# A change to a kernel

A Trainium2 kernel in raw Bass. Each change is traced through the code before it is run; then its result is given, and at the end why.

## The inputs

The reference program's inputs, by name, type and shape:

~~~text
x: float32 [4, 512, 256]
ctx_1024: float32 [4, 512, 256]
itok_BxS2_4_31999: int32 [4, 512]
ctxb_2048x64: float32 [4, 512, 64]
mask_1xS2_bf0: bool [1, 512]
L0_xattn_m_norm_w: float32 [256]
L0_xattn_in_proj_w: float32 [256, 1288]
L0_xattn_conv_w: float32 [768, 4]
L0_xattn_conv_b: float32 [768]
L0_xattn_dt_bias: float32 [8]
L0_xattn_A_log: float32 [8]
L0_xattn_D_skip: float32 [8]
L0_xattn_gnorm_w: float32 [512]
L0_xattn_out_proj_w: float32 [512, 256]
L0_xattn_ca_ln_w: float32 [256]
L0_xattn_ca_ln_b: float32 [256]
L0_xattn_Wq: float32 [256, 256]
L0_xattn_Wk: float32 [256, 256]
L0_xattn_Wv: float32 [256, 256]
L0_xattn_Wo: float32 [256, 256]
L1_xattn_W_q: float32 [256, 128]
L1_xattn_W_k: float32 [256, 128]
L1_xattn_W_v: float32 [256, 128]
L1_xattn_W_o: float32 [128, 256]
L1_xattn_w1: float32 [256, 256]
L1_xattn_b1: float32 [256]
L1_xattn_w2: float32 [256, 256]
L1_xattn_b2: float32 [256]
L2_xattn_q_norm_g: float32 [256]
L2_xattn_q_norm_b: float32 [256]
L2_xattn_kv_norm_g: float32 [256]
L2_xattn_kv_norm_b: float32 [256]
L2_xattn_Wq: float32 [256, 256]
L2_xattn_Wk: float32 [256, 256]
L2_xattn_Wv: float32 [256, 256]
L2_xattn_Wo: float32 [256, 256]
L2_xattn_bo: float32 [256]
L3_xattn_A: float32 [64, 64]
L3_xattn_Bmat: float32 [256, 64]
L3_xattn_Cmat: float32 [64, 256]
L3_xattn_W_in: float32 [256, 256]
L3_xattn_b_in: float32 [256]
L3_xattn_W_qkv: float32 [768, 256]
L3_xattn_b_qkv: float32 [768]
L3_xattn_W_o: float32 [256, 256]
L3_xattn_b_o: float32 [256]
L3_xattn_W_prog: float32 [256, 64]
L3_xattn_b_prog: float32 [256]
L3_xattn_g1: float32 [256]
L3_xattn_beta1: float32 [256]
L3_xattn_g2: float32 [256]
L3_xattn_beta2: float32 [256]
~~~

## The kernel

This version passes the check below. Parts that the changes do not touch are left out, as marked.

~~~python
from contextlib import ExitStack
import numpy as np
import concourse.bass as bass
from concourse import mybir
F32 = mybir.dt.float32
BF16 = mybir.dt.bfloat16
I32 = mybir.dt.int32
ALU = mybir.AluOpType
ACT = mybir.ActivationFunctionType
AX = mybir.AxisListType.X
P = 128
NB = 4
T = 512
D = 256
KD = D // P
# ... lines 16 to 21 stand in the diff
NST = 128
HM = 8
HP = DI // HM
XBC = DI + 2 * NST
XG = XBC // P
# ... lines 27 to 49 left out
QUADS = [(G, q) for G, (c, li, b) in enumerate(STAGES) for q in range(LAYERS[li].quads)]
NQ = len(QUADS)
TURN = NQ // NCH
FIRST_QUAD = [min(i for i, (g, _) in enumerate(QUADS) if g == G) for G in range(NS)]
OCTETS = [(G, w) for G, (c, li, b) in enumerate(STAGES) for w in range(LAYERS[li].quads // 2)]
OCTET_AT = {gw: o for o, gw in enumerate(OCTETS)}
# ... lines 56 to 66 left out
def pack_plan():
    sizes = [
        ("ident", P), ("neghalf", 1), ("inv512", 1),
        ("kvg2", KD), ("kvb2", KD), ("g31", KD), ("b31", KD), ("bk3", KD),
        ("mnorm", KD), ("gnorm", 4), ("convw", XG * CONV), ("convb", XG), ("dtb", HM), ("alog", HM), ("dskip", HM),
# ... lines 72 to 88 left out
PLAN, NPACK = pack_plan()
CUTS = [0] + [PLAN[name][0] for name in ("wk0", "wv0", "inw", "wq0")] + [NPACK]
def after_steps(li):
    step = dict(rd=0, rdT=1, on=2, wo=2, add=3)
# ... lines 93 to 95 left out
    step.update(xT=tp + 1, q=tp + 1, qT=tp + 2, u_hT=tp + 2, u_u=tp + 2, u_out=tp + 3)
# ... lines 97 to 101 left out
for _o, (_G, _w) in enumerate(OCTETS):
# ... lines 103 to 114 left out
def build(nc, x, ctx_in, probs, maskf, pack, kd, vd, out):
    with ExitStack() as stack:
# ... lines 117 to 119 left out
        def sem(name):
            if name not in sems:
                sems[name] = stack.enter_context(nc.semaphore(name))
            return sems[name]
        W = sb("W", [P, NPACK])
        def w(name, parts=None):
            a, n = PLAN[name]
            v = W[:, a:a + n]
            return v if parts is None else v.rearrange("p (k n) -> p k n", k=parts)
# ... lines 129 to 131 left out
        def wide(ap, n):
            return ap.unsqueeze(2).to_broadcast([P, ap.shape[1], n])
# ... lines 134 to 147 left out
        negA = sb("negA", [P, HM])
# ... lines 149 to 167 left out
        keep = UTraw[:, 12 * NT * HM:12 * NT * HM + T]
# ... lines 169 to 172 left out
        xc = [a1.take(XG * T).rearrange("p (g t) -> p g t", g=XG) for _ in range(NB)]
# ... lines 174 to 184 left out
        dts = UTraw[:, 0:12 * NT * HM].rearrange("p (i a h) -> p i a h", i=12, a=NT)
        Hst = SSraw[:, :].rearrange("p (b n) -> p b n", b=NB)
        a2 = Carve(arena[:, rest:17920])
        class Room:
            def __init__(self, at, seg, i):
                self.y, self.y2, self.xdt, self.zt, self.xr, self.xw, uT = (at.take(DI) for _ in range(7))
                self.uT = uT.rearrange("p (k n) -> p k n", k=4)
                self.seg = seg.rearrange("p (h n) -> p h n", h=HM)
                self.BG = sb(f"BG{i}", [P, 2, P])
                self.st = sb(f"stm{i}", [P, 4])
        seg0 = a2.take(HM * P)
        seg1 = a2.take(HM * P)
        rooms = [Room(Carve(W[:, PLAN["wk0"][0]:PLAN["wprog3"][0]]), seg0, 0), Room(a2, seg1, 1)]
        dAm = sb("dAm", [P, HM, P])
        dec = sb("dec", [P, 3, NT, HM])
# ... lines 200 to 216 left out
        ps = stack.enter_context(nc.psum_tensor("ps", [P, 8, 512], F32))
        bank = [[ps[:, 4 * s + i, :] for i in range(4)] for s in range(2)]
# ... lines 219 to 223 left out
        item = [ps[:, 6, :], ps[:, 7, :]]
        def item_of(k, j):
            b, at = divmod(k, NCH)
            return None if at == 0 else (b, 2 * (at - 1) + j)
        def number(bg):
            return bg[0] * XG + bg[1]
# ... lines 230 to 233 left out
        def first_bank(b):
            return bank[0][(b + 1) % NB]
# ... lines 236 to 248 left out
        def _(sp):
# ... lines 250 to 268 left out
            for k in range(NT):
                b, kt = divmod(k, NCH)
# ... lines 271 to 282 left out
            for G, (c, li, b) in enumerate(STAGES):
# ... lines 284 to 290 left out
            for i in range((NCH - 1) * NB):
                sp.wait_ge(sem("o_row"), i + 1)
                c, b = divmod(i, NB)
# ... lines 294 to 299 left out
        def _(pool):
# ... lines 301 to 304 left out
            pool.memset(ones_b[:, :], 1.0).then_inc(sem("zeroed"), 1)
            for i in range(NF):
                ins = pool.memset(xpad[i][:, 0:CONV - 1], 0.0)
            ins.then_inc(sem("zeroed"), 1)
# ... lines 309 to 316 left out
            def sum_probs():
                pool.wait_ge(sem("pb_in"), 16)
                nc.gpsimd.tensor_tensor(pbs, pb[:, :, 0, :], pb[:, :, 1, :], ALU.add).then_inc(sem("mod_pb"), 1)
                for i in range(2, NCH):
                    pool.wait_ge(sem("mod_pb"), i - 1)
                    nc.gpsimd.tensor_tensor(pbs, pbs, pb[:, :, i, :], ALU.add).then_inc(sem("mod_pb"), 1)
            def gate_root(k):
                t = rooms[k % 2].st
# ... lines 325 to 327 left out
                nc.gpsimd.tensor_scalar(t[:, 1:2], t[:, 0:1], 1.0 / DI, 4.0 * EPS, ALU.mult, ALU.add).then_inc(sem("m2_ve"), 1)
# ... lines 329 to 336 left out
            for k in range(NT):
                if k + 2 < NT:
                    c_root(k + 2)
                if k % NCH == NCH - 1 and k + 1 < NT:
# ... lines 341 to 349 stand in the diff
            pool.wait_ge(sem("m_soft"), 19)
            pool.wait_ge(sem("par1"), 16)
            masked_dA(0)
# ... lines 353 to 366 left out
            pool.memset(UT[:, 0, :], 0.0).then_inc(sem("zeroed"), 1)
# ... lines 368 to 383 left out
        def _(act):
# ... lines 385 to 397 left out
            def ctx_keys(k):
                X, s = side[k % 2], k % 2
                act.wait_ge(sem("c_proj"), 4 * k + 2)
                if k >= 2:
                    act.wait_ge(sem(f"c_st{s}"), 32 * (k // 2))
                nc.scalar.copy(KS[s][:, 3:5, :], X[2][:, 0:D].rearrange("p (g n) -> p g n", g=2))
                for g in range(2):
                    nc.scalar.activation(KS[s][:, 5 + g, :], X[2][:, D + g * P:D + (g + 1) * P],
                                         ACT.Identity, bias=col("bk3", g))
            def ctx_values(k):
                act.wait_ge(sem("c_proj"), 4 * k + 3)
                nc.scalar.copy(VS[k % 2][:, 0:384], side[k % 2][0][:, 0:384]).then_inc(sem("c_act"), 1)
            def keep_xT(b):
                act.wait_ge(sem("xt_tp"), 2 * b + 1)
                if b == 0:
                    act.wait_ge(sem("zeroed"), 2)
                nc.scalar.activation(XT[b][:, 0, :], item[0], ACT.Identity, scale=col("mnorm", 0)).then_inc(sem("xt_act"), 1)
            def keep_item(k, j):
                if item_of(k, j) is None:
                    return
                f = number(item_of(k, j))
                act.wait_ge(sem("m_in"), f + 1)
                if f >= NF:
                    act.wait_ge(sem("m_silu"), f - NF + 1)
                g = f % XG
                nc.scalar.copy(xpad[f % NF][:, CONV - 1:], item[j])
                nc.scalar.activation(acc[f % NF], item[j], ACT.Identity, bias=col("convb", g),
                                     scale=col("convw", g * CONV + CONV - 1)).then_inc(sem("m_fa"), 1)
            def silu(k, j):
                if item_of(k, j) is None:
                    return
                f = number(item_of(k, j))
                b, g = divmod(f, XG)
                act.wait_ge(sem("m_fc"), (f + 1) * (CONV - 1))
                if f == (NB - 1) * XG:
                    act.wait_ge(sem("mask_rows"), 16 * 12)
                nc.scalar.activation(xc[b][:, g, :], acc[f % NF], ACT.Silu).then_inc(sem("m_silu"), 1)
            ctx_ev(0)
            for k in range(NT):
                if k:
                    keep_item(k - 1, 1)
                if k + 1 < NT:
                    ctx_ev(k + 1)
# ... lines 441 to 460 stand in the diff
                act.wait_ge(sem("L0_xtp"), b + 1)
                for kk in range(KD):
                    ins = nc.scalar.activation(first_xT_of[b][:, kk, :], first_bank(b)[:, kk * P:(kk + 1) * P], ACT.Identity,
                                               bias=col("lnb0", kk), scale=col("lng0", kk))
                ins.then_inc(sem("L0_xT"), 1)
            def first_qT(b):
# ... lines 467 to 484 stand in the diff
                    elif k >= 2:
# ... lines 486 to 491 stand in the diff
                        act.wait_ge(sem("m_out"), k - 2)
                    nc.scalar.copy(rooms[(k - 1) % 2].uT.rearrange("p k n -> p (k n)"), bank[(k - 1) % 2][1]).then_inc(sem("m_uT"), 1)
                if k < NT:
                    act.wait_ge(sem("m_xr"), k + 1)
                    for h in range(HM):
# ... lines 497 to 503 stand in the diff
                        for b in FIRST_AT[NT - 2]:
                            first_xT(b)
                        for b in FIRST_AT[NT - 2]:
                            first_qT(b)
                    if k < FT:
                        act.wait_ge(sem("m_xdt"), k + 1)
                    for h in range(HM if k < FT else 0):
                        ins = nc.scalar.activation(r.xw[:, h * HP:(h + 1) * HP], r.xdt[:, h * HP:(h + 1) * HP], ACT.Identity,
                                                   scale=dec[:, 1, k, h:h + 1])
                    if k < FT:
                        ins.then_inc(sem("m_xw"), 1)
# ... lines 515 to 521 stand in the diff
                act.wait_ge(sem("m_utp"), NT)
                act.wait_ge(sem("m_out"), NT - 2)
                nc.scalar.copy(rooms[(NT - 1) % 2].uT.rearrange("p k n -> p (k n)"), bank[(NT - 1) % 2][1]).then_inc(sem("m_uT"), 1)
            def picks():
# ... lines 526 to 605 left out
            def weights_of(Q, a):
# ... lines 607 to 610 left out
                nc.scalar.activation(Pr[:, a, :], ps[:, a, :], ACT.Exp, bias=nmax[:, u % 32:u % 32 + 1],
# ... lines 612 to 667 left out
        def _(dve):
            def mask_parts():
                nc.vector.tensor_scalar(m_tmp[:, 0, :], m_row[:, :].bitcast(I32), -1e9, None, ALU.mult).then_inc(sem("mod_dve"), 1)
# ... lines 671 to 680 left out
            def mod_rows():
                dve.wait_ge(sem("mod_mm"), 2)
                nc.vector.tensor_tensor(cm[S3:, :], item[0][S3:S3 + NB, 0:D], w("bprog3")[S3:S3 + NB, :],
                                        ALU.add).then_inc(sem("mod_dve"), 1)
            own = dict(stats=0, sums=0)
            def norm_stats(kind, n, i, src):
# ... lines 687 to 691 left out
                nc.vector.tensor_scalar(st[i][:, 8:9], st[i][:, 7:8], EPS, None, ALU.add).then_inc(sem(f"{kind}_ve"), 1)
            def norm_rows(kind, n, i, src, dst):
                dve.wait_ge(sem(f"{kind}_rs"), n)
                nc.vector.tensor_scalar(dst, src, st[i][:, 6:7], st[i][:, 9:10], ALU.subtract,
                                        ALU.mult).then_inc(sem(f"{kind}_nrm"), 1)
# ... lines 697 to 703 left out
            def ctx_keys(k):
                X, s, kt = side[k % 2], k % 2, k % NCH
                dve.wait_ge(sem("c_proj"), 4 * k + 1)
                if k >= 2:
                    dve.wait_ge(sem(f"c_st{s}"), 32 * (k // 2))
                nc.vector.tensor_tensor(KS[s][:, 0:2, :], X[1][:, 0:256].rearrange("p (g n) -> p g n", g=2),
                                        keep[:, kt * P:(kt + 1) * P].unsqueeze(1).to_broadcast([P, 2, P]), ALU.mult)
                nc.vector.tensor_copy(KS[s][:, 2, :], X[1][:, 256:384]).then_inc(sem("c_keys"), 1)
            def ctx_values(k):
                X, s = side[k % 2], k % 2
                dve.wait_ge(sem("c_proj"), 4 * k + 4)
                nc.vector.tensor_copy(VS[s][:, 384:640], X[1][:, 0:256])
                dve.wait_ge(sem("c_act"), k + 1)
                if k == 0:
                    dve.wait_ge(sem("par_v"), 16)
                nc.vector.tensor_tensor(VS[s][:, 640:896], X[1][:, 256:512], w("bv3"), ALU.add).then_inc(sem("c_dve"), 1)
            def x_square(k):
                b, c = divmod(k, NCH)
# ... lines 722 to 725 left out
                nc.vector.tensor_tensor_reduce(out=NX[:, c, :], in0=RES[:, c * NB + b, :], in1=RES[:, c * NB + b, :],
                                               scale=1.0, scalar=0.0, op0=ALU.mult, op1=ALU.add,
                                               accum_out=stx[:, 0, b, c:c + 1]).then_inc(sem("x_ss"), 1)
                if c == NCH - 1:
                    dve.wait_ge(sem("x_ss"), k + 1)
                    nc.vector.tensor_scalar(stx[:, 1, b, :], stx[:, 0, b, :], 1.0 / D, EPS, ALU.mult,
                                            ALU.add).then_inc(sem("x_ve"), 1)
            def x_rows(b):
                dve.wait_ge(sem("x_rs"), b + 1)
                for c in range(NCH):
                    ins = nc.vector.tensor_scalar(NX[:, c, :], RES[:, c * NB + b, :], stx[:, 2, b, c:c + 1], None, ALU.mult)
                ins.then_inc(sem("x_nrm"), 1)
            def keep_xT(b):
                dve.wait_ge(sem("xt_tp"), 2 * b + 2)
                nc.vector.tensor_scalar(XT[b][:, 1, :], item[1], col("mnorm", 1), None, ALU.mult).then_inc(sem("xt_dve"), 1)
            def conv(k, j):
                if item_of(k, j) is None:
                    return
                f = number(item_of(k, j))
                g = f % XG
                dve.wait_ge(sem("m_fa"), f + 1)
                for i in range(CONV - 1):
                    if i:
                        dve.wait_ge(sem("m_fc"), f * (CONV - 1) + i)
                    nc.vector.scalar_tensor_tensor(acc[f % NF], xpad[f % NF][:, i:i + T], col("convw", g * CONV + i),
                                                   acc[f % NF], ALU.mult, ALU.add).then_inc(sem("m_fc"), 1)
            def out_weights():
                dve.wait_ge(sem("par1"), 16)
                for k in range(4):
                    ins = nc.vector.tensor_scalar(w("outw", 4)[:, k, :], w("outw", 4)[:, k, :], col("gnorm", k), None, ALU.mult)
                ins.then_inc(sem("weights"), 1)
            def late_weights():
                dve.wait_ge(sem("par_late"), 16)
                nc.vector.tensor_scalar(at2[0:S3, 0:S3], W[0:S3, PLAN["at3"][0]:PLAN["at3"][0] + S3], 0.5, None, ALU.mult)
                nc.vector.tensor_scalar(bq3[:, :], w("bq3"), L3.scale, None, ALU.mult)
                nc.vector.tensor_scalar(half16q[:, :], w("half16"), L1.scale, None, ALU.mult)
                nc.vector.tensor_copy(cm[0:S3, :], W[0:S3, PLAN["cmat3"][0]:PLAN["cmat3"][0] + D]).then_inc(sem("weights"), 1)
            d = lambda k: dts[:, k, :, :]
            def time_steps(b):
                dve.wait_ge(sem("m_dt0"), b + 1)
                ins = nc.vector.tensor_tensor(dts[:, 0, b::NB, :], item[0][:, 0:NCH * HM].rearrange("p (c h) -> p c h", c=NCH),
                                              w("dtb").unsqueeze(1).to_broadcast([P, NCH, HM]), ALU.add)
                ins.then_inc(sem("m_dt"), 1)
            def softplus_front():
                dve.wait_ge(sem("m_dt"), NB)
# ... lines 771 to 777 stand in the diff
                nc.vector.reciprocal(d(9), d(4)).then_inc(sem("m_soft"), 1)
                dve.wait_ge(sem("m_soft"), 5)
                nc.vector.tensor_tensor(d(5), d(3), d(9), ALU.mult).then_inc(sem("m_soft"), 1)
                dve.wait_ge(sem("m_soft"), 6)
# ... lines 782 to 790 stand in the diff
                nc.vector.scalar_tensor_tensor(d(10), d(8), 2.0, d(1), ALU.mult, ALU.add).then_inc(sem("m_soft"), 1)
                dve.wait_ge(sem("m_exp"), 2)
                nc.vector.tensor_scalar(negA[:, :], negA[:, :], -1.0, None, ALU.mult).then_inc(sem("m_exp"), 1)
                dve.wait_ge(sem("m_exp"), 3)
                dve.wait_ge(sem("m_soft"), 18)
                nc.vector.tensor_tensor(d(11), d(10), negA[:, :].unsqueeze(1).to_broadcast([P, NT, HM]),
                                        ALU.mult).then_inc(sem("m_soft"), 1)
# ... lines 798 to 802 left out
            nc.vector.tensor_scalar(keep, keep.bitcast(I32), -1.0, 1.0, ALU.mult, ALU.add)
# ... lines 804 to 806 left out
            dve.wait_ge(sem("zeroed"), 2)
            for k in range(NT):
                b, at = divmod(k, NCH)
                if k == NCH:
                    mod_rows()
                if at == 1:
# ... lines 813 to 819 stand in the diff
                    conv(k - 1, 1)
# ... lines 821 to 830 stand in the diff
                    x_rows(b + 1)
                else:
                    ctx_values(k)
                    if b + 1 < NB:
# ... lines 835 to 850 stand in the diff
                    late_weights()
                if k == NT - 1:
                    first_rows(0)
                    first_rows(1)
                if k < NT:
# ... lines 856 to 861 stand in the diff
                        dve.wait_ge(sem("m_H"), k - 1)
# ... lines 863 to 877 stand in the diff
                    nc.vector.scalar_tensor_tensor(RES[:, k - 1, :], bank[(k - 1) % 2][0][:, 0:D],
                                                   rooms[(k - 1) % 2].st[:, 2:3], RES[:, k - 1, :],
                                                   ALU.mult, ALU.add).then_inc(sem("m_x1"), 1)
                if k == NT - 1:
                    first_stats(2)
                    first_stats(3)
# ... lines 884 to 904 stand in the diff
            def last_sum():
                dve.wait_ge(sem("m2_rs"), NT)
                dve.wait_ge(sem("m_out"), NT)
                nc.vector.scalar_tensor_tensor(RES[:, NT - 1, :], X[0][:, 0:D], q.st[:, 2:3], RES[:, NT - 1, :],
                                               ALU.mult, ALU.add).then_inc(sem("m_x1"), 1)
# ... lines 910 to 917 left out
            def add(dst, src, other, name, n):
                nc.vector.tensor_tensor(dst, src, other, ALU.add).then_inc(sem(name), 1)
                dve.wait_ge(sem(name), n)
            def add_more(dst, src, other):
                own["sums"] += 1
                add(dst, src, other, "row_sum", own["sums"])
            def chain_of(o, b):
# ... lines 925 to 939 left out
                else:
                    nc.vector.tensor_copy(rdw.rearrange("p (h n) -> p h n", h=8), wide(rden[:, :], 32)).then_inc(sem("rdw"), 1)
# ... lines 942 to 944 left out
                if l.dh == 16:
                    nc.vector.tensor_tensor(oT[i][:, wq, :], ov[o % 2][:, 0:P], X[:, D:D + P], ALU.mult).then_inc(sem("on"), 1)
                else:
                    nc.vector.tensor_tensor(oT[i][:, 0:2, :].rearrange("p a n -> p (a n)"), ov[o % 2], X[:, D:],
                                            ALU.mult).then_inc(sem("on"), 1)
# ... lines 950 to 953 left out
                yield step["add"]
                dve.wait_ge(sem(f"{l.name}_op"), n)
                if li == 0:
                    add(row, res, X[:, D:2 * D], "x2", n)
                if li == 1:
                    add(row, row, X[:, D:2 * D], "x3", n)
# ... lines 960 to 966 left out
                if li == 2:
                    nc.vector.tensor_tensor(orows[i], X[:, D:2 * D], w("bo2"), ALU.add).then_inc(sem("L2_pre"), 1)
# ... lines 969 to 977 left out
            def silu_step(c, j):
                n = c * P + j
                dve.wait_ge(sem("r_th"), n + 1)
                nc.vector.scalar_tensor_tensor(R2[0:S3, j + 1, :], th3[:, :], 1.0, psR[0:S3, NB * j:NB * (j + 1)],
                                               ALU.add, ALU.mult).then_inc(sem("r_r"), 1)
                if j == P - 1:
# ... lines 984 to 986 left out
                    nc.vector.scalar_tensor_tensor(SS[0:S3, c * P:(c + 1) * P, :], R2[0:S3, 1:, :], 0.5,
                                                   UT[:, c * P + 1:(c + 1) * P + 1, :], ALU.mult, ALU.add
# ... lines 989 to 1001 left out
            def keep_odd_values(Q):
# ... lines 1003 to 1008 left out
                nc.vector.scalar_tensor_tensor(ov[o % 2][:, 0:P], psT[:, 0:P], col("half16", 1), ov[o % 2][:, 0:P], ALU.mult,
                                               ALU.add).then_inc(sem("u_cv"), 1)
# ... lines 1011 to 1043 left out
            nc.vector.tensor_scalar(R2[0:S3, 0, :], R2[0:S3, 0, :], 0.5, None, ALU.mult).then_inc(sem("e_half"), 1)
            for i in range((NCH - 1) * NB):
                dve.wait_ge(sem("o_mm"), (i | 1) + 1)
                nc.vector.tensor_tensor(RES[:, i, :], RES[:, i, :], early_out(i), ALU.add).then_inc(sem("o_row"), 1)
            dve.wait_ge(sem("e_r"), P)
            nc.vector.tensor_tensor(SS[0:S3, T - P:, :], R2[0:S3, 1:, :], UT[:, T - P + 1:, :], ALU.add).then_inc(sem("e_half"), 1)
            for b in range(NB):
                dve.wait_ge(sem("o_mm"), (NCH - 1) * NB + b + 1)
                row = RES[:, (NCH - 1) * NB + b, :]
                nc.vector.tensor_tensor(row, row, ps[:, b, 0:D], ALU.add).then_inc(sem("o_row"), 1)
        @block.tensor
        def _(pe):
            mm = nc.tensor.matmul
# ... lines 1057 to 1061 left out
            def proj_T(dst, wname, src, n):
                for g in range(n):
                    for kk in range(KD):
                        ins = mm(dst[:, g * P:(g + 1) * P], w(wname, KD)[:, kk, g * P:(g + 1) * P], src[:, kk, :],
                                 start=kk == 0, stop=kk == KD - 1)
                return ins
            def proj(dst, wname, src, n, parts=KD, at_col=0):
                for kk in range(parts):
                    ins = mm(dst, src[:, kk, :], w(wname, parts)[:, kk, at_col:at_col + n], start=kk == 0, stop=kk == parts - 1)
# ... lines 1071 to 1081 left out
            def ctx_keys(k):
                X, s = side[k % 2], k % 2
                pe.wait_ge(sem("c_ev"), k + 1)
                if k >= 2:
                    pe.wait_ge(sem("c_dve"), k - 1)
                if k == 0:
                    pe.wait_ge(sem("par_k"), 16)
                proj_T(X[1][:, 0:256], "wk0", cT[s][0], 2)
                proj_T(X[1][:, 256:384], "wk1", cT[s][0], 1).then_inc(sem("c_proj"), 1)
                proj_T(X[2][:, 0:256], "wk2", cT[s][1], 2)
                proj_T(X[2][:, 256:512], "wk3", cT[s][2], 2).then_inc(sem("c_proj"), 1)
            def ctx_values(k):
                X, s = side[k % 2], k % 2
                if k == 0:
                    pe.wait_ge(sem("par_v"), 16)
                proj(X[0][:, 0:256], "wv0", cT[s][0], 256)
                proj(X[0][:, 256:384], "wv1", cT[s][0], 128).then_inc(sem("c_proj"), 1)
                pe.wait_ge(sem("c_keys"), k + 1)
                proj(X[1][:, 0:256], "wv2", cT[s][1], 256)
                proj(X[1][:, 256:512], "wv3", cT[s][2], 256).then_inc(sem("c_proj"), 1)
            def items(k, j):
                b, at = divmod(k, NCH)
                if at == 0:
                    if k:
                        pe.wait_ge(sem("m_fa"), b * XG + j - 1)
                    if k == NCH and j == 0:
                        pe.wait_ge(sem("mod_dve"), 7)
                    pe.wait_ge(sem("x_nrm"), b + 1)
                    for c in range(NCH):
                        ins = nc.tensor.transpose(item[j][:, c * P:(c + 1) * P], NX[:, c, j * P:(j + 1) * P], ident)
                    ins.then_inc(sem("xt_tp"), 1)
                    return
                f = number(item_of(k, j))
                if at == 1:
                    pe.wait_ge(sem("xt_act"), b + 1)
                    if j or b == 0:
                        pe.wait_ge(sem("par1"), 16)
                    pe.wait_ge(sem("xt_dve"), b + 1)
                else:
                    pe.wait_ge(sem("m_fa"), f - 1)
                    if at == 2 and j == 0:
                        pe.wait_ge(sem("m_dt"), b + 1)
                    if k == 3 and j == 0:
                        pe.wait_ge(sem("mod_pmT"), 1)
                g = f % XG
                for kk in range(KD):
                    ins = mm(item[j], inw[:, kk, DI + g * P:DI + (g + 1) * P], XT[b][:, kk, :], start=kk == 0, stop=kk == KD - 1)
                ins.then_inc(sem("m_in"), 1)
            def time_steps(b):
                pe.wait_ge(sem("m_fa"), b * XG + 1)
                for c in range(NCH):
                    for kk in range(KD):
                        ins = mm(item[0][:, c * HM:(c + 1) * HM], XT[b][:, kk, c * P:(c + 1) * P], inw[:, kk, DI + XBC:],
                                 start=kk == 0, stop=kk == KD - 1)
                ins.then_inc(sem("m_dt0"), 1)
            ctx_turn(0)
# ... lines 1138 to 1147 stand in the diff
                    pe.wait_ge(sem("m_fa"), 3)
                    pe.wait_ge(sem("mod_pb"), NCH - 1)
                    for b in range(NB):
                        ins = mm(item[0][0:S3, b:b + 1], pbs[:, b, :], w("inv512"), start=True, stop=True)
                    ins.then_inc(sem("mod_mm"), 1)
                if k == 3:
                    pe.wait_ge(sem("m_fa"), 5)
                    a = PLAN["wprog3"][0]
# ... lines 1156 to 1166 stand in the diff
                pe.wait_ge(sem("pre_nrm"), b + 1)
                turn(first_bank(b)[:, 0:D], first_nrm[b], KD).then_inc(sem("L0_xtp"), 1)
            def first_q(b):
                pe.wait_ge(sem("L0_xT"), b + 1)
                proj_T(first_bank(b)[:, D:], "wq0", first_xT_of[b], L0.groups).then_inc(sem("L0_q"), 1)
# ... lines 1172 to 1177 stand in the diff
                part = slice(c * P, (c + 1) * P)
                xs = xc[b]
                if k < NT:
                    pe.wait_ge(sem("m_dAm"), k + 1)
                    if k >= 2:
                        pe.wait_ge(sem("m_uT"), k - 1)
                        pe.wait_ge(sem("m_x1"), k - 1)
                        pe.wait_ge(sem("m_H" if k < FT + 2 else "m_zs"), k - 1)
                    for i in range(2):
                        ins = mm(X[1 + i], w("tri_gt"), dAm[:, 4 * i:4 * i + 4, :].rearrange("p h n -> p (h n)"),
                                 start=True, stop=True)
                    ins.then_inc(sem("m_rows"), 1)
                    if k < NB:
# ... lines 1191 to 1202 stand in the diff
                if k < NT:
# ... lines 1204 to 1210 stand in the diff
                    pe.wait_ge(sem("m_xr"), k + 1)
                    for kk in range(KD):
                        ins = mm(X[3], XT[b][:, kk, part], inw[:, kk, 0:DI], start=kk == 0, stop=kk == KD - 1)
                    ins.then_inc(sem("m_z"), 1)
                if k:
                    pe.wait_ge(sem("m_uT"), k)
# ... lines 1217 to 1223 stand in the diff
                        first_q(b)
                    pe.wait_ge(sem("m_zs"), NT - 1)
                if k < NT:
                    pe.wait_ge(sem("m_M"), 2 * k + 2)
                    pe.wait_ge(sem("m_xdt"), k + 1)
                    for h in range(HM):
                        ins = mm(X[2][:, h * HP:(h + 1) * HP], r.seg[:, h, :], r.xdt[:, h * HP:(h + 1) * HP], start=True,
                                 stop=True)
                    ins.then_inc(sem("m_intra"), 1)
                    if k < FT:
                        pe.wait_ge(sem("m_xw"), k + 1)
                        pe.wait_ge(sem("m_zs"), k + 1)
                        mm(X[3], r.BG[:, 0, :], r.xw, start=True, stop=True).then_inc(sem("m_state"), 1)
            pe.wait_ge(sem("m_x1"), NT - 1)
            pe.wait_ge(sem("mask_rows"), 16 * 12)
            for b in FIRST_AT[NT - 1]:
                first_turn(b)
# ... lines 1241 to 1247 stand in the diff
                proj(bank[(NT - 1) % 2][0][:, 0:D], "outw", rooms[(NT - 1) % 2].uT, D, 4).then_inc(sem("m_out"), 1)
            def queries(kind, l, n, b, step, freed=None):
                i = b % 2
                yield step["tp"]
# ... lines 1252 to 1262 left out
            def chain_of(o, b):
# ... lines 1264 to 1271 left out
                elif G < 2:
                    pe.wait_ge(sem("L0_qT"), NB)
                else:
# ... lines 1275 to 1277 left out
                    elif p + 1 < NCH:
# ... lines 1279 to 1308 left out
                for kk in range(KD):
                    ins = mm(X[0:S3, 0:P], w("bmat3", KD)[:, kk, :], hT[i][:, kk, :], start=kk == 0, stop=kk == KD - 1)
                ins.then_inc(sem("u_u"), 1)
                if c + 1 < NCH:
# ... lines 1313 to 1319 stand in the diff
            def last_preload(part):
                a3 = PLAN["at3"][0]
                weight = W[0:S3, a3:a3 + S3]
                at = (NCH - 1) * P
                if part == 0:
                    pe.wait_ge(sem("r_last"), NCH - 1)
                    pe.wait_ge(sem("u_out"), NB * NCH - 1)
                    mm(psR[0:S3, :], weight, UT[:, at:at + P, :].rearrange("p t b -> p (t b)"),
                       start=True, stop=True, skip_group_check=True).then_inc(sem("e_pre"), 1)
                else:
                    pe.wait_ge(sem("u_out"), NB * NCH)
                    mm(psR[0:S3, NB:].rearrange("p (t b) -> p t b", b=NB)[:, :, NB - 1], weight, UT[:, at + 1:at + P, NB - 1],
                       start=False, stop=True, skip_group_check=True)
            def early_outs(h):
                for i in EARLY_OUT.get(h, ()):
                    c, b = divmod(i, NB)
# ... lines 1336 to 1340 left out
                    mm(early_out(i), SS[:, c * P:(c + 1) * P, b], cm[:, :], start=True, stop=True).then_inc(sem("o_mm"), 1)
            def state_step(c, j, by_32=False):
# ... lines 1343 to 1349 left out
                if by_32:
                    for r in range(0, S3, 32):
                        ins = mm(psR[r:r + 32, NB * j:NB * (j + 1)], at2[:, r:r + 32], R2[:, j, :], start=False, stop=True,
                                 skip_group_check=True)
                    ins.then_inc(sem("r_z"), 1)
                else:
                    mm(psR[:, NB * j:NB * (j + 1)], at2[:, :], R2[:, j, :], start=False, stop=True,
                       skip_group_check=True).then_inc(sem("r_z"), 1)
            def scores(Q):
# ... lines 1359 to 1369 left out
                for g in range(4):
                    rows = slice(32 * g, 32 * g + 32)
                    ins = mm(ps[:, g, :], qT[b][rows, q, :], Ks[G % 4][rows, l.key_group(q), :], start=True, stop=l is not L0)
                if l is L0:
                    for g in range(4):
                        rows = slice(32 * g, 32 * g + 3)
                        ins = mm(ps[:, g, :], ones_b[rows, :], m_rows[rows, :], start=False, stop=True)
# ... lines 1377 to 1387 left out
            def values(Q):
# ... lines 1389 to 1395 left out
                for kt in range(NCH):
                    for g in range(4):
                        first = l.key_group(q) * P + 32 * g
                        ins = mm(psT[32 * g:32 * g + 32, 0:P], Vs[G % 4][:, kt, first:first + 32],
# ... lines 1400 to 1437 left out
            for j in range(P):
                if j:
                    pe.wait_ge(sem("e_r"), j)
                mm(psR[0:S3, NB * j:NB * (j + 1)], W[0:S3, a3:a3 + S3], R2[0:S3, j, :], start=False, stop=True,
# ... lines 1442 to 1444 left out
            for b in range(NB):
                mm(ps[:, b, 0:D], SS[:, T - P:, b], cm[:, :], start=True, stop=True).then_inc(sem("o_mm"), 1)
def kernel(**inputs):
# ... lines 1448 to 1500 left out
    for name, (first, n) in PLAN.items():
# ... lines 1502 to 1517 left out
~~~

## The check

Each version is built for the chip and then run in the instruction-level simulator with its race detector on. The run must end, and the outputs must be finite and agree with the reference within bounds. A version can fail by a data race, a semaphore race, a deadlock, NaN or inf, wrong values, a read of memory that it has not written, or a refusal by the build. The simulator fills memory that was never written with NaN and refuses most reads of bytes that still belong to an earlier tile.

## Change 1, to the kernel above

~~~diff
--- before.py
+++ after.py
@@ -16,6 +16,8 @@
 NCH = T // P
 NT = NB * NCH
 FT = (NCH - 1) * NB
+Z_AT = [2 * k - min(k, NB) for k in range(NT + 1)]
+Y_AT = [4 * k - 2 * min(k, NB) for k in range(NT + 1)]
 FIRST_AT = {NT - 2: (0, 1), NT - 1: (2, 3)}
 EPS = 1e-5
 DI = 512
@@ -341,9 +343,6 @@
                     x_root(k // NCH + 1)
                 if k == 0:
                     sum_probs()
-                if k == 4:
-                    pool.wait_ge(sem("mod_mm"), 1)
-                    pool.memset(Hst[:, :, :], 0.0).then_inc(sem("zeroed"), 1)
             def masked_dA(k):
                 nc.gpsimd.tensor_tensor(dAm[:, :, :], w("tri_le").unsqueeze(1).to_broadcast([P, HM, P]),
                                         wide(dts[:, 11, k, :], P), ALU.mult).then_inc(sem("m_dAm"), 1)
@@ -441,20 +440,23 @@
                 if k == 3:
                     act.wait_ge(sem("mod_mm"), 1)
                     nc.scalar.copy(pmT[:, :], item[0][0:S3, 0:NB]).then_inc(sem("mod_pmT"), 1)
-                if k:
-                    silu(k - 1, 0)
-                ctx_keys(k)
-                if k % NCH == 0:
-                    keep_xT(k // NCH)
-                keep_item(k, 0)
-                if k:
-                    silu(k - 1, 1)
-                ctx_values(k)
                 if k == NT - 2:
                     act.wait_ge(sem("m_soft"), 3)
                     nc.scalar.activation(dts[:, 3, :, :], dts[:, 2, :, :], ACT.Exp).then_inc(sem("m_exp"), 1)
                     nc.scalar.activation(negA[:, :], w("alog"), ACT.Exp).then_inc(sem("m_exp"), 1)
-            keep_item(NT - 1, 1)
+                if k:
+                    silu(k - 1, 0)
+                if k == NT - 1:
+                    keep_item(k, 0)
+                    keep_item(k, 1)
+                ctx_keys(k)
+                if k % NCH == 0:
+                    keep_xT(k // NCH)
+                if k < NT - 1:
+                    keep_item(k, 0)
+                if k:
+                    silu(k - 1, 1)
+                ctx_values(k)
             silu(NT - 1, 0)
             silu(NT - 1, 1)
             def first_xT(b):
@@ -467,18 +469,22 @@
                 act.wait_ge(sem("L0_q"), b + 1)
                 nc.scalar.activation(qT[b][:, 0:L0.quads, :].rearrange("p q n -> p (q n)"), first_bank(b)[:, D:2 * D], ACT.Copy,
                                      scale=L0.scale).then_inc(sem("L0_qT"), 1)
-            act.wait_ge(sem("m_decs"), 1)
-            nc.scalar.activation(dec[:, :, :, :].rearrange("p g k n -> p (g k n)"), bank[0][0][:, 0:3 * NT * HM],
-                                 ACT.Exp).then_inc(sem("m_dec"), 1)
+            def decays():
+                act.wait_ge(sem("m_decs"), 1)
+                nc.scalar.activation(dec[:, :, :, :].rearrange("p g k n -> p (g k n)"), item[0][:, 0:3 * NT * HM],
+                                     ACT.Exp).then_inc(sem("m_dec"), 1)
             for k in range(NT):
                 r, X = rooms[k % 2], bank[k % 2]
-                if k < NT:
+                def intra_weights():
                     act.wait_ge(sem("m_rows"), 2 * k + 1)
                     if k >= 2:
                         act.wait_ge(sem("m_intra"), k - 1)
                     for i in range(2):
                         ins = nc.scalar.activation(r.seg[:, 4 * i:4 * i + 4, :].rearrange("p g n -> p (g n)"), X[1 + i], ACT.Exp)
                     ins.then_inc(sem("m_E"), 1)
+                if k < NT:
+                    if k:
+                        intra_weights()
                     act.wait_ge(sem("m_rows"), 2 * k + 2)
                     if 2 <= k < FT + 2:
                         act.wait_ge(sem("m_state"), k - 1)
@@ -486,6 +492,9 @@
                         act.wait_ge(sem("m_intra"), k - 1)
                     nc.scalar.copy(r.BG[:, 0, :], X[0][:, 0:NST])
                     nc.scalar.copy(r.xr, X[3]).then_inc(sem("m_xr"), 1)
+                    if k == 0:
+                        intra_weights()
+                        decays()
                 if k:
                     act.wait_ge(sem("m_utp"), k)
                     if k >= 3:
@@ -497,7 +506,7 @@
                         ins = nc.scalar.activation(r.y2[:, h * HP:(h + 1) * HP], r.xr[:, h * HP:(h + 1) * HP], ACT.Identity,
                                                    scale=col("dskip", h))
                     ins.then_inc(sem("m_xD"), 1)
-                    act.wait_ge(sem("m_z"), 2 * k + 2)
+                    act.wait_ge(sem("m_z"), Z_AT[k + 1])
                     nc.scalar.activation(r.zt, X[3], ACT.Tanh, scale=0.5).then_inc(sem("m_zt"), 1)
                     if k == NT - 1:
                         act.wait_ge(sem("par_late"), 16)
@@ -515,7 +524,7 @@
                     if k == NT - 1:
                         for b in FIRST_AT[k]:
                             first_xT(b)
-                    act.wait_ge(sem("m_y"), 4 * k + 4)
+                    act.wait_ge(sem("m_y"), Y_AT[k + 1])
                     nc.scalar.activation(r.y2, r.y, ACT.Square, accum_out=r.st[:, 0:1]).then_inc(sem("m2_ss"), 1)
             act.wait_ge(sem("weights"), 2)
             def keep_last_uT():
@@ -771,7 +780,7 @@
                 nc.vector.tensor_scalar(d(1), d(0), 0.0, None, ALU.max).then_inc(sem("m_soft"), 2)
                 dve.wait_ge(sem("m_soft"), 2)
                 nc.vector.scalar_tensor_tensor(d(2), d(1), -2.0, d(0), ALU.mult, ALU.add).then_inc(sem("m_soft"), 1)
-            def softplus():
+            def softplus_series():
                 dve.wait_ge(sem("m_exp"), 1)
                 nc.vector.tensor_scalar(d(4), d(3), 2.0, None, ALU.add).then_inc(sem("m_soft"), 1)
                 dve.wait_ge(sem("m_soft"), 4)
@@ -782,9 +791,13 @@
                 nc.vector.tensor_tensor(d(6), d(5), d(5), ALU.mult).then_inc(sem("m_soft"), 1)
                 dve.wait_ge(sem("m_soft"), 7)
                 nc.vector.tensor_scalar(d(7), d(6), 1.0 / 19, None, ALU.mult).then_inc(sem("m_soft"), 1)
-                for n, q in enumerate((17, 15, 13, 11, 9, 7, 5, 3)):
+                series(0, 4)
+            def series(a, b):
+                for n, q in tuple(enumerate((17, 15, 13, 11, 9, 7, 5, 3)))[a:b]:
                     dve.wait_ge(sem("m_soft"), n + 8)
                     nc.vector.scalar_tensor_tensor(d(7), d(7), 1.0 / q, d(6), ALU.add, ALU.mult).then_inc(sem("m_soft"), 1)
+            def softplus():
+                series(4, 8)
                 dve.wait_ge(sem("m_soft"), 16)
                 nc.vector.scalar_tensor_tensor(d(8), d(7), 1.0, d(5), ALU.add, ALU.mult).then_inc(sem("m_soft"), 1)
                 dve.wait_ge(sem("m_soft"), 17)
@@ -813,7 +826,10 @@
                     keep_xT(b)
                 if at == 2:
                     time_steps(b)
-                ctx_keys(k)
+                if k == NT - 2:
+                    softplus_front()
+                if k < NT - 1:
+                    ctx_keys(k)
                 if k + 2 < NT:
                     ctx_norm(k + 2)
                 if k:
@@ -821,10 +837,13 @@
                 if k == 3:
                     mask_parts()
                 if k == NT - 2:
-                    softplus_front()
+                    softplus_series()
                 if k == NT - 1:
                     softplus()
+                    ctx_keys(k)
                 conv(k, 0)
+                if k == NT - 1:
+                    conv(k, 1)
                 if at == NCH - 1 and b + 1 < NB:
                     x_square(NCH * (b + 1) + at)
                     ctx_values(k)
@@ -835,16 +854,13 @@
                         x_square(NCH * (b + 1) + at)
                 if k == NT // 2:
                     out_weights()
-            conv(NT - 1, 1)
-            dve.wait_ge(sem("zeroed"), 3)
-            dve.wait_ge(sem("m_dec"), 1)
             def first_stats(b):
                 norm_stats("pre", b + 1, b % 2, RES[:, b, :])
             def first_rows(b):
                 norm_rows("pre", b + 1, b % 2, RES[:, b, :], first_nrm[b])
             hv = lambda a: a.rearrange("p (h n) -> p h n", h=HM)
             for k in range(NT):
-                r, X, b = rooms[k % 2], bank[k % 2], k % NB
+                r, X, (c, b) = rooms[k % 2], bank[k % 2], divmod(k, NB)
                 if k == 1:
                     dve.wait_ge(sem("m_silu"), NB * XG)
                 if k == NT // 2:
@@ -856,6 +872,8 @@
                     dve.wait_ge(sem("m_xr"), k + 1)
                     nc.vector.tensor_tensor(r.BG[:, 1, :], X[0][:, P:2 * P], w("tri_le"), ALU.mult).then_inc(sem("m_M"), 1)
                     dve.wait_ge(sem("m_M"), 2 * k + 1)
+                    if k == 0:
+                        dve.wait_ge(sem("m_E"), 1)
                     nc.vector.tensor_tensor(r.seg, r.seg, r.BG[:, 1, :].unsqueeze(1).to_broadcast([P, HM, P]),
                                             ALU.mult).then_inc(sem("m_M"), 1)
                     if 2 <= k < FT + 2:
@@ -863,15 +881,19 @@
                     elif k >= 2:
                         dve.wait_ge(sem("m_intra"), k - 1)
                     nc.vector.tensor_tensor(hv(r.xdt), hv(r.xr), wide(dts[:, 10, k, :], HP), ALU.mult).then_inc(sem("m_xdt"), 1)
-                    dve.wait_ge(sem("m_z"), 2 * k + 1)
                     if k >= 2:
                         dve.wait_ge(sem("m_utp"), k - 1)
-                    nc.vector.tensor_tensor(hv(r.y), hv(X[1]), wide(dec[:, 0, k, :], HP), ALU.mult).then_inc(sem("m_y"), 1)
+                    if c:
+                        if k == NB:
+                            dve.wait_ge(sem("m_dec"), 1)
+                        dve.wait_ge(sem("m_z"), Z_AT[k] + 1)
+                        nc.vector.tensor_tensor(hv(r.y), hv(X[1]), wide(dec[:, 0, k, :], HP), ALU.mult).then_inc(sem("m_y"), 1)
                     dve.wait_ge(sem("m_zt"), k + 1)
                     nc.vector.scalar_tensor_tensor(r.zt, r.zt, 1.0, X[3], ALU.add, ALU.mult).then_inc(sem("m_zs"), 1)
-                    dve.wait_ge(sem("m_y"), 4 * k + 1)
                     dve.wait_ge(sem("m_xD"), k + 1)
-                    nc.vector.tensor_tensor(r.y, r.y, r.y2, ALU.add).then_inc(sem("m_y"), 1)
+                    if c:
+                        dve.wait_ge(sem("m_y"), Y_AT[k] + 1)
+                        nc.vector.tensor_tensor(r.y, r.y, r.y2, ALU.add).then_inc(sem("m_y"), 1)
                 if k:
                     dve.wait_ge(sem("m2_rs"), k)
                     dve.wait_ge(sem("m_out"), k)
@@ -884,21 +906,25 @@
                     first_rows(2)
                     first_rows(3)
                 if k < NT:
-                    dve.wait_ge(sem("m_y"), 4 * k + 2)
+                    if c:
+                        dve.wait_ge(sem("m_y"), Y_AT[k] + 2)
                     dve.wait_ge(sem("m_intra"), k + 1)
-                    nc.vector.tensor_tensor(r.y, r.y, X[2], ALU.add).then_inc(sem("m_y"), 1)
-                    dve.wait_ge(sem("m_y"), 4 * k + 3)
+                    nc.vector.tensor_tensor(r.y, r.y if c else r.y2, X[2], ALU.add).then_inc(sem("m_y"), 1)
+                    dve.wait_ge(sem("m_y"), Y_AT[k + 1] - 1)
                     dve.wait_ge(sem("m_zs"), k + 1)
                     nc.vector.tensor_tensor(r.y, r.y, r.zt, ALU.mult).then_inc(sem("m_y"), 1)
-                    if k < FT:
+                    if 0 < c < NCH - 1:
                         dve.wait_ge(sem("m_xw"), k + 1)
                         nc.vector.tensor_tensor(hv(r.xdt), hv(Hst[:, b, :]), wide(dec[:, 2, k, :], HP), ALU.mult).then_inc(sem("m_Hd"), 1)
                     if k == NT - 2:
                         first_stats(0)
                     if k == NT - 2:
                         first_stats(1)
-                    if k < FT:
-                        dve.wait_ge(sem("m_Hd"), k + 1)
+                    if c == 0:
+                        dve.wait_ge(sem("m_state"), k + 1)
+                        nc.vector.tensor_copy(Hst[:, b, :], X[3]).then_inc(sem("m_H"), 1)
+                    elif k < FT:
+                        dve.wait_ge(sem("m_Hd"), k - NB + 1)
                         dve.wait_ge(sem("m_state"), k + 1)
                         nc.vector.tensor_tensor(Hst[:, b, :], r.xdt, X[3], ALU.add).then_inc(sem("m_H"), 1)
             q, X = rooms[(NT - 1) % 2], bank[(NT - 1) % 2]
@@ -1138,10 +1164,15 @@
             for k in range(NT):
                 if k + 1 < NT:
                     ctx_turn(k + 1)
+                if k == NT - 1:
+                    items(k, 0)
+                    items(k, 1)
                 ctx_keys(k)
-                items(k, 0)
+                if k < NT - 1:
+                    items(k, 0)
                 ctx_values(k)
-                items(k, 1)
+                if k < NT - 1:
+                    items(k, 1)
                 if k % NCH == 1:
                     time_steps(k // NCH)
                 if k == 2:
@@ -1156,11 +1187,11 @@
                     mm(item[0][S3:S3 + NB, 0:D], pmT[:, :], W[0:S3, a:a + D], start=True, stop=True).then_inc(sem("mod_mm"), 1)
             pe.wait_ge(sem("c_act"), NT)
             pe.wait_ge(sem("c_dve"), NT - 1)
-            pe.wait_ge(sem("zeroed"), 3)
+            pe.wait_ge(sem("m_fa"), NB * XG - 1)
             pe.wait_ge(sem("weights"), 1)
             pe.wait_ge(sem("m_soft"), 19)
             for q, name in enumerate(("tri_le", "tri_gt", "ones")):
-                ins = mm(bank[0][0][:, q * NT * HM:(q + 1) * NT * HM], w(name), dts[:, 11, :, :].rearrange("p a h -> p (a h)"),
+                ins = mm(item[0][:, q * NT * HM:(q + 1) * NT * HM], w(name), dts[:, 11, :, :].rearrange("p a h -> p (a h)"),
                          start=True, stop=True)
             ins.then_inc(sem("m_decs"), 1)
             def first_turn(b):
@@ -1172,6 +1203,7 @@
             for k in range(NT):
                 r, X = rooms[k % 2], bank[k % 2]
                 if k == 1:
+                    pe.wait_ge(sem("m_dec"), 1)
                     pe.wait_ge(sem("c_dve"), NT)
                     pe.wait_ge(sem("m_fa"), NB * XG)
                 c, b = divmod(min(k, NT - 1), NB)
@@ -1191,12 +1223,10 @@
                         pe.wait_ge(sem("m_silu"), XG * (k + 1))
                     for g in range(4):
                         nc.tensor.transpose(X[3][:, g * P:(g + 1) * P], xs[:, g, part], ident)
-                    if k == 0:
-                        pe.wait_ge(sem("m_dec"), 1)
                     nc.tensor.transpose(X[0][:, 0:P], xs[:, 4, part], ident)
                     mm(X[0][:, P:2 * P], xs[:, 4, part], xs[:, 5, part], start=True, stop=True).then_inc(sem("m_rows"), 1)
                 def turn_last_rows():
-                    pe.wait_ge(sem("m_y"), 4 * k)
+                    pe.wait_ge(sem("m_y"), Y_AT[k])
                     turn(bank[(k - 1) % 2][1], rooms[(k - 1) % 2].y, 4).then_inc(sem("m_utp"), 1)
                 if 0 < k <= FT:
                     turn_last_rows()
@@ -1204,7 +1234,7 @@
                     pe.wait_ge(sem("m_E"), k + 1)
                     if c:
                         pe.wait_ge(sem("m_H"), k - NB + 1)
-                    mm(X[1], xs[:, 5, part], Hst[:, b, :], start=True, stop=True).then_inc(sem("m_z"), 1)
+                        mm(X[1], xs[:, 5, part], Hst[:, b, :], start=True, stop=True).then_inc(sem("m_z"), 1)
                 if k > FT:
                     turn_last_rows()
                 if k < NT:
@@ -1217,7 +1247,7 @@
                     proj(bank[(k - 1) % 2][0][:, 0:D], "outw", rooms[(k - 1) % 2].uT, D, 4).then_inc(sem("m_out"), 1)
                 if k == NT - 1:
                     pe.wait_ge(sem("weights"), 2)
-                    pe.wait_ge(sem("m_y"), 4 * (NT - 2) + 3)
+                    pe.wait_ge(sem("m_y"), Y_AT[NT - 1] - 1)
                     for b in FIRST_AT[NT - 2]:
                         first_turn(b)
                     for b in FIRST_AT[NT - 2]:
@@ -1241,7 +1271,7 @@
             for b in FIRST_AT[NT - 1]:
                 first_q(b)
             def last_turn():
-                pe.wait_ge(sem("m_y"), 4 * NT)
+                pe.wait_ge(sem("m_y"), Y_AT[NT])
                 turn(bank[(NT - 1) % 2][1], rooms[(NT - 1) % 2].y, 4).then_inc(sem("m_utp"), 1)
             def last_out():
                 pe.wait_ge(sem("m_uT"), NT)
@@ -1313,7 +1343,7 @@
                     yield from queries("pre", L0, n + NB, b, next_steps(NEXT, 7), ("u_out", n))
             def preload(c):
                 a3 = PLAN["at3"][0]
-                pe.wait_ge(sem("zeroed"), 4)
+                pe.wait_ge(sem("zeroed"), 3)
                 pe.wait_ge(sem("u_out"), NB * (c + 1))
                 mm(psR, W[0:S3, a3:a3 + P], UT[:, c * P:(c + 1) * P, :].rearrange("p t b -> p (t b)"),
                    start=True, stop=True, skip_group_check=True)
~~~

### Trace

1. The diff in order.
 - Constants `Z_AT` and `Y_AT`.
 - Pool: the `Hst` memset goes, with its wait on `mod_mm` and its `zeroed` increment.
 - ACT context loop: the softplus Exp pair moves up; at k=15 both `keep_item` calls move ahead of `ctx_keys`.
 - ACT scan: the `dec` Exp becomes `decays()`, reads `item[0]` and runs inside k=0; at k=0 the seg Exp follows `xr`; `m_z` and `m_y` targets change.
 - DVE: the softplus series is split and moved; `ctx_keys` and `conv` are reordered at k=14 and 15; waits on `zeroed` 3 and `m_dec` go.
 - DVE scan: for c=0 the inter-chunk y, its add and `m_Hd` are skipped, and `Hst` is copied from X[3].
 - PE: items are reordered at k=15; decays go to `item[0]`; the `m_dec` wait moves from k=0 to k=1; the X[1] inter-chunk matmul runs only for c>0; `preload` waits for `zeroed` 3.

2. Counters. NT=16, NB=4, FT=12. `Z_AT` is 0,1,2,3,4,6,8,...,28. A c=0 step increments `m_z` once (the z projection), others twice; after k=0 it is 1, after k=4 it is 6, after k=15 it is 28. `Y_AT` is 0,2,4,6,8,12,...,56: a c=0 step increments twice, others four times. `Y_AT[k + 1] - 1` is 1 at k=0 and 11 at k=4, the count after the X[2] add. `m_Hd` now rises for k=4..11, and `k - NB + 1` is 1..8. `m_H` still rises 12 times. All agree.

3. `zeroed`. Remaining increments are `ones_b`, `xpad` and `UT`, so `preload`'s 3 means all of them, as 4 did before. `Hst` is first written by `tensor_copy(Hst[:, b, :], X[3])` for b=0..3, each before the matmul that first reads it, at k=4..7, which waits `m_H` k-3. The removed `mod_mm` order is kept: the copy waits `m_state`, later on the PE queue than `mod_mm`.

4. Softplus. Front leaves `m_soft` at 3; the series part goes 4..8, then `series(0, 4)` waits 8..11 and reaches 12; `series(4, 8)` waits 12..15 and reaches 16; then 17, 18, 19. At k=14 ACT waits `m_soft` 3 before its Exp. DVE reaches the front after `time_steps(3)`, needing `m_dt0` 4, from PE's k=13, needing `m_fa` 19, from ACT's k=13. No cycle.

5. k=15 items. PE item f=22 waits `m_fa` 21, f=23 waits 22; ACT's `keep_item(14, 1)` supplies the latter first. ACT's `keep_item(15, 1)` waits `m_silu` 24-NF, while silus through f=20 (count 21) precede it. This closes if NF is at least 3; with NF=2 ACT would wait for its own later `silu(14, 1)`. NF's line is left out, so this stays open. DVE then serves conv(14,1), softplus, `ctx_keys(15)`, conv 22 and 23; PE's `ctx_keys(15)` needs none of these, so nothing closes a cycle there.

6. Where decays land. `item[0]` is bank 6, also `bank[1][2]`. Its last item reader is f=22, and `m_fa` 23 = `NB * XG - 1` covers it. `time_steps(3)`'s DVE read is closed by `m_dt` 4 before item 20. The next writer is PE's k=1 seg matmul, after `pe.wait_ge(sem("m_dec"), 1)`. Three times 128 columns fit 512. Scan step k=0 uses banks 0 to 3 only, so there is no bank conflict with ACT's read.

7. X[1] for c=0. PE still waits `m_E` k+1 outside the `if c`, so the later y transpose into X[1] follows ACT's read. For c=0 `r.y2` is read after `m_xD` k+1, and ACT's Square overwrites it after `Y_AT[k + 1]`. DVE's seg multiply used `m_xr` as proof of the Exp; at k=0 the order is reversed, and the added `m_E` 1 closes that.

8. Readers of `dec`. DVE's `dec[:, 0]` starts at k=4, after `m_dec` 1; `dec[:, 2]` also from k=4. ACT's own reader starts at k=0: `scale=dec[:, 1, k, h:h + 1]` in the `xw` loop. Question: what orders ACT's read at k=0 after ACT's write in `decays()`?
 Before, ACT waited `m_rows` 2 after issuing the Exp, and PE raised `m_rows` to 2 only after its k=0 `m_dec` wait. That was a round trip through the write's completion.
 Now ACT at k=0 waits `m_rows` 2, copies BG and `xr`, waits `m_rows` 1, runs the seg Exp (`m_E`), waits `m_decs` and writes `dec` (`m_dec`). It then waits `m_xr` 1, `m_z` 1 and `m_xdt` 1 before `xw`.

9. Each of those waits tested. `m_xr` 1 was raised by the copy before `dec`. `m_z` 1 comes from PE after `m_E` 1 and `m_xr` 1; PE's `m_dec` wait is now at k=1. `m_xdt` 1 comes from DVE after `m_xr`, `m_M` and `m_E` 1; DVE's `m_dec` wait is at k=4, and its `m_xD` wait comes after the xdt instruction. None follows the completion of `decays()`.

10. Does queue order on ACT suffice? The Trainium skill's VectorE page says a same-engine read-after-write needs a semaphore, and names a ScalarE accumulator output read stale as the next op's `scale`. Eight dskip activations and a Tanh stand between here, so a stale value on silicon is not shown; but no wait gives an edge. The kernel itself holds ACT to this: `act.wait_ge(sem("m_xr"), k + 1)` waits on ACT's own copy before ACT reads `r.xr`. From k=1 on, ACT's `m_utp` 1 follows PE's `m_dec` wait, so only the k=0 read is open.

11. Weighing. Counters, banks, `Hst` and the softplus split close. The `dec` write and the k=0 `xw` read have no semaphore path on any schedule, so a race report is the likely first failure. A k=15 deadlock from a hidden NF of 2 would come sooner, but no printed line supports it. The forecast is a data race.

Verdict before the run: it fails with a data race (chance of passing: 24 in 100).

### Result

The version failed with a data race.

~~~text
RaceCondition: Single-core race (core 0)
READ(dec) without proper synchronization with prior op WRITE(dec) which is Activation instruction #229, but this READ is only synchronized with Activation instructions through #228.
Prior Instruction I-1037 : ACT Activation wait:S[m_decs]>=1 out=[dt.float32@dec_set:[[384, 128], [1, 384]]] in=[dt.float32@ps_set+3072:[[4096, 128], [1, 384]], 0, 1, 0] func=ActivationFunctionType.Exp  update:S[m_dec]++1
Current Instruction I-1050 : ACT Activation wait:S[m_xdt]>=1 out=[dt.float32@W_set+2760:[[14896, 128], [1, 64]]] in=[dt.float32@W_set+1224:[[14896, 128], [1, 64]], 0, dt.float32@dec_set+128:[[384, 128], [1, 1]], 0] func=ActivationFunctionType.Identity 
~~~

## Trying a fix

Steps 8 to 10 found this fault. I-1037 is the Exp in `decays()`, Activation #229, which raises `m_dec`. I-1050 is the first `xw` instruction at k=0, reading `dec_set+128`, that is `dec[:, 1, 0, 0:1]`. Its `m_xdt` 1 proves ACT only through #228. ACT needs `m_dec` 1 there.

~~~diff
--- before.py
+++ after.py
@@ -517,4 +517,6 @@
                     if k < FT:
                         act.wait_ge(sem("m_xdt"), k + 1)
+                    if k == 0:
+                        act.wait_ge(sem("m_dec"), 1)
                     for h in range(HM if k < FT else 0):
                         ins = nc.scalar.activation(r.xw[:, h * HP:(h + 1) * HP], r.xdt[:, h * HP:(h + 1) * HP], ACT.Identity,
~~~

`m_dec` rises once, on completion of the Exp, so the new wait orders all eight `xw` reads at k=0 and every later ACT read of `dec`. The Exp stands earlier in ACT's queue and needs only `m_decs`, so no cycle arises. DVE and PE keep their waits at k=4 and k=1. The remaining risk is a second race in the reordered scan, perhaps on left-out overlaps in `arena`, `UTraw` or `SSraw`; the printed counts close. Chance of passing: 84 in 100.

The patched version passed the check.

The run confirms that the wait on `m_dec` closes the race, and that no second fault shows in the scan, the risk the forecast named; the patched version was not run on a chip. The patch cures the fault. It gives up only the freedom to start the k=0 `xw` loop before the `dec` Exp has completed. The dskip activations and the Tanh still come ahead of the wait, and no part of the change is lost.

## Why change 1 failed

On ACT or DVE, a read that follows a write on the same engine needs a wait that only the write's completion can meet, or an explicit drain; queue order is neither. The check enforces this, and the Trainium skill's VectorE page says that AWS's compiler likewise treats a same-engine read-after-write as needing a semaphore. Before the change PE's `m_dec` wait, ahead of its second `m_rows` increment at k=0, gave ACT that order. DVE's `m_dec` wait ahead of its scan loop gave it a second time, through `m_xdt`; the change moved both waits past k=0. Harm on a chip is unclear, since nine activations and waits on other engines stand between.

The trace in hindsight. The forecast of a data race was right. Steps 8 to 10 decided it, by testing each wait between `decays()` and the k=0 `xw` read, and they hold. Step 5 left NF open because its line is left out; the patched version keeps that order and passes, so the doubt of a deadlock at k=15 is settled. Step 10 rightly stopped short of claiming a stale value on silicon.

To carry over. When a producer moves past a wait, or another engine's wait on its semaphore moves later, list every reader again, the producer's own engine included, and find for each a wait that follows the write's completion.
